# A change to a kernel

A Trainium2 kernel in raw Bass. Each change is traced through the code before it is run; then its result is given, and at the end why.

## The inputs

From the reference program:

~~~python
kernel_name = 'mk_vit_tower_d1_tok_img512_r4_383f45'
~~~

The reference program's inputs, by name, type and shape:

~~~text
x: float32 [128, 3, 224, 224]
L0_tok_W: float32 [128, 2352]
L0_tok_b: float32 [128]
L0_tok_class_token: float32 [1, 128]
L0_tok_pos_embed: float32 [65, 128]
L0_attn_in_proj_w: float32 [128, 128]
L0_attn_conv_v_w: float32 [64, 1, 3]
L0_attn_conv_hs_w: float32 [64, 1, 3]
L0_attn_hs_proj_w: float32 [24, 64]
L0_attn_dt_proj_w: float32 [64, 8]
L0_attn_dt_proj_b: float32 [64]
L0_attn_A_log: float32 [64, 8]
L0_attn_D_param: float32 [64]
L0_attn_out_proj_w: float32 [128, 128]
L0_ffn_w_gating: float32 [128, 6]
L0_ffn_gamma: float32 [128]
L0_ffn_w1: float32 [6, 128, 512]
L0_ffn_w2: float32 [6, 512, 128]
~~~

## The kernel

This version passes the check below. Parts that the changes do not touch are left out, as marked.

~~~python
import concourse.bass as bass
from concourse import mybir
from concourse.alu_op_type import AluOpType as ALU
from contextlib import ExitStack
F32 = mybir.dt.float32
I32 = mybir.dt.int32
ACT = mybir.ActivationFunctionType
AX = mybir.AxisListType
ds = bass.ds
B, C, IMG = 128, 3, 224
NP, PATCH = 8, 28
K = C * PATCH * PATCH
D = 128
L = NP * NP + 1
G = 2
GB = B // G
HB = GB // 2
NS = 8
CH = D // 2
E = 6
H = 512
CL = 8
CW = CL * GB
NC = (L - 1) // CL
KT = -(-K // 128)
KR = K - (KT - 1) * 128
SK = 3
SLOTS = (KT - 1) // SK
TT = 4
NT = 1 + NC * TT
NX = 40
LW = L * HB
XW = LW // 5
SD = 2
NSC = 32 // SD
SEQ = SD * NS
EPS = 1e-5
GATE_EPS = 1e-9
C_ID, C_TRI, C_ONE, C_E8, C_K128, C_J = 0, 128, 256, 384, 390, 423
C_TOK = C_J + NX
C_N = C_TOK + NT
RW = D + 2
NO_TOKEN = 1 << 20
NU = 10
def tower(nc, x_main, x_rem, w_main, w_rem, tok_b, cls, pos, w_in, cw_v, cw_h, w_hs, w_dt, b_dt,
          a_log, d_par, w_out, w_gate, gamma, w1, w2, consts, out):
    ctx = ExitStack()
    with ctx:
        def sb(name, shape, dt=F32):
            return ctx.enter_context(nc.sbuf_tensor(name, shape, dt))
        def sem(name):
            return ctx.enter_context(nc.semaphore(name))
        ring = sb("ring", [128, SLOTS, SK * CW])
        ring_rem = sb("ring_rem", [KR, 2, CW])
        wt = sb("wt", [128, KT - 1, D])
        wt_rem = sb("wt_rem", [KR, D])
        cst = sb("cst", [128, C_N])
        col = sb("col", [128, 24])
        posT = sb("posT", [128, L])
        win = sb("win", [128, D])
        lhs_xd = sb("lhs_xd", [128, 128])
        lhs_dt = sb("lhs_dt", [128, 128])
# ... lines 63 to 66 left out
        hC = sb("hC", [128, G, RW])
# ... lines 68 to 80 left out
        uz = sb("uz", [128, LW])
        deltaT = sb("deltaT", [128, LW])
        duT = sb("duT", [128, LW])
        xdT = sb("xdT", [128, LW])
        yT = sb("yT", [128, LW])
        tA = sb("tA", [128, 2, SEQ * L])
        tB = sb("tB", [128, 2, SEQ * L])
# ... lines 88 to 98 left out
        ps = [ctx.enter_context(nc.psum_tensor(f"ps{i}", [128, 512], F32)) for i in range(8)]
        psT = ps[0:2]
        psA, psB, psV = ps[2], ps[3], ps[4]
        psM = ps[5:7]
        psG = ps[7]
        xsd = nc.dram_tensor("expert_scratch", [G * NX * 128, RW], F32).ap()
# ... lines 105 to 114 left out
        fill = yT[:, 0:1024].bitcast(I32)
        NZ = -(-G * NX * RW // 1024)
# ... lines 117 to 120 left out
        cwv, cwh = col[:, 8:11], col[:, 11:14]
        s_const = sem("s_const")
        s_const_a = sem("s_const_a")
        s_slot = [sem(f"s_slot{i}") for i in range(SLOTS)]
        s_rem = [sem(f"s_rem{i}") for i in range(2)]
        s_zero_set = sem("s_zero_set")
        s_zero = sem("s_zero")
        s_ew = sem("s_ew")
        s_init = sem("s_init")
        s_init_a = sem("s_init_a")
# ... lines 131 to 134 left out
        s_tm = sem("s_tm")
        s_stat = sem("s_stat")
        s_rstd = sem("s_rstd")
        s_xn = sem("s_xn")
# ... lines 139 to 142 left out
        s_conv = sem("s_conv")
        s_silu = sem("s_silu")
        s_pm = sem("s_pm")
        s_pm_out = sem("s_pm_out")
# ... lines 147 to 151 left out
        s_y = sem("s_y")
# ... lines 153 to 172 left out
        s_dn = sem("s_dn")
        s_dn_out = sem("s_dn_out")
        s_add = [sem(f"s_add{i}") for i in range(NU // 2)]
        block = ctx.enter_context(nc.Block())
        def over_chunks(eng, body, group_start):
            for g in range(G):
                group_start(g)
                body(NC * g, 0, g, 0)
                body(NC * g + 1, 1, g, 1)
                with eng.Fori(1, NC // 2) as i:
                    body(i * 2 + NC * g, 0, g, 2)
                    body(i * 2 + (NC * g + 1), 1, g, 2)
        def widths_of(j):
            return [GB] if j == 0 else [128] * TT
        @block.sync
        def _(sp):
            n = 0
            def load(dst, src):
                sp.dma_start(dst, src).then_inc(s_const, 16)
            load(cst[:, :], consts)
            load(col[:, 0:1], tok_b)
            load(col[:, 1:2], cls)
            load(posT[:, :], pos)
            load(wt[:, :, :], w_main)
            load(wt_rem[:, :], w_rem)
            load(win[:, :], w_in)
            for half in range(2):
                p = slice(CH * half, CH * half + CH)
                load(cwv[p, :], cw_v)
                load(cwh[p, :], cw_h)
                load(col[p, 2:3], b_dt)
                load(col[p, 3:4], d_par)
            def chunk(c, h, g, first):
                for s in range(SLOTS):
                    if not (g == 0 and first == 0):
                        sp.wait_ge(s_ring_used, (SLOTS + 1) * (c - 1) + s + 1)
                    sp.dma_start(ring[:, s, :], x_main[ds(c, 1), s, :, :].rearrange("o p f -> (o p) f")).then_inc(s_slot[s], 16)
                if not (g == 0 and first < 2):
                    sp.wait_ge(s_ring_used, (SLOTS + 1) * (c - 1))
                sp.dma_start(ring_rem[:, h, :], x_rem[ds(c, 1), :, :].rearrange("o p f -> (o p) f")).then_inc(s_rem[h], 16)
            over_chunks(sp, chunk, lambda g: None)
            sp.wait_ge(s_ring_used, (SLOTS + 1) * G * NC)
            sp.dma_start(w1_sb.rearrange("p (e h) -> p e h", e=E), w1).then_inc(s_ew, 16)
            sp.dma_start(w2_sb.rearrange("p (e c d) -> p (e c) d", e=E, c=H // 128), w2).then_inc(s_ew, 16)
            for g in range(G):
# ... lines 218 to 232 left out
                with sp.Fori(1, NX // NU) as i:
                    for q in range(NU // 2):
                        sp.wait_ge(s_add[q], i * 32 + 32 * (NX // NU) * g)
                        sp.dma_start(xs_sb[:, 2 * q:2 * q + 2, :],
                                     xs_v[ds(i * (NU // 2) + q, 1)].rearrange("o p t d -> (o p) t d")).then_inc(s_xs[q], 16)
            for q in range(NU // 2):
                sp.wait_ge(s_add[q], 32 * (NX // NU) * G)
        @block.tensor
        def _(pe):
            def tok_ktile(c, h, t):
                if t < KT - 1:
                    if t % SK == 0:
                        pe.wait_ge(s_slot[t // SK], 16 * (c + 1))
                    m = pe.matmul(psT[h][:, :], wt[:, t, :], ring[:, t // SK, (t % SK) * CW:(t % SK + 1) * CW],
                                  start=(t == 0), stop=False)
                    if t % SK == SK - 1:
                        m.then_inc(s_ring_used, 1)
                else:
                    pe.wait_ge(s_rem[h], 8 * c + (16 - 8 * h))
                    pe.matmul(psT[h][:, :], wt_rem[:, :], ring_rem[:, h, :], start=False, stop=True).then_inc(s_ring_used, 1)
            def to_tokens(src, widths):
                for t, w in enumerate(widths):
                    m = pe.transpose(psA[0:w, t * D:(t + 1) * D], src[:, t * 128:t * 128 + w], ident)
                m.then_inc(s_tm, 1)
            def to_channels(widths, q):
                for t, w in enumerate(widths):
                    m = pe.transpose(psB[:, t * 128:t * 128 + w], xn[q][0:w, t, :], ident[0:w, 0:w])
                m.then_inc(s_cm, 1)
            def in_proj(n, width):
                pe.wait_ge(s_xnT, n + 1)
                if not (type(n) is int and n == 0):
                    pe.wait_ge(s_vh_out, n)
                v = xnT[0][:, 0:width * GB].rearrange("p (l b) -> p l b", b=GB)
                for kind in range(2):
                    for half in range(2):
                        m = pe.matmul(psV[CH * half:CH * half + CH, kind * 256:kind * 256 + width * HB],
                                      win[:, CH * kind:CH * kind + CH], v[:, :, HB * half:HB * half + HB],
                                      start=True, stop=True)
                m.then_inc(s_vh, 1)
            def unit_1(n, c):
                pe.wait_ge(s_tok_out, c + 1)
                pe.wait_ge(s_xn, n)
                to_tokens(stage[0], [128] * TT)
            def unit_2(n):
                pe.wait_ge(s_xn, n + 1)
                pe.wait_ge(s_xnT, n)
                to_channels([128] * TT, 0)
            def chunk(c, h, g, first):
                prev = not (g == 0 and first == 0)
                if g > 0 or first == 2:
                    pe.wait_ge(s_tok_out, c - 1)
                for t in range(KT):
                    if prev and t == 3:
                        unit_1(c, c - 1)
                    if prev and t == 9:
                        unit_2(c)
                    if prev and t == 15:
                        in_proj(c, CL)
                    tok_ktile(c, h, t)
            pe.wait_ge(s_const, 16 * 15)
            pe.wait_ge(s_init, 3)
            to_tokens(hC[:, 0, :], [128])
            pe.wait_ge(s_xn, 1)
            to_channels([128], 0)
            in_proj(0, 1)
            def scan_projections(g):
                pe.wait_ge(s_init_a, 1)
                pe.wait_ge(s_silu, g + 1)
                for i in range(10):
                    k = 10 * g + i
                    if k >= 2:
                        pe.wait_ge(s_pm_out, k - 1)
                    if i == 5:
                        pe.wait_ge(s_pm_out, k)
                    src, lhs = (uz, lhs_xd) if i < 5 else (yT, lhs_dt)
                    pe.matmul(psM[k % 2][:, 0:XW], lhs[:, :], src[:, (i % 5) * XW:(i % 5 + 1) * XW],
                              start=True, stop=True).then_inc(s_pm, 1)
            for g in range(G):
                chunk(NC * g, 0, g, 0)
                chunk(NC * g + 1, 1, g, 1)
                if g == 1:
                    scan_projections(0)
                with pe.Fori(1, NC // 2) as i:
                    chunk(i * 2 + NC * g, 0, g, 2)
                    chunk(i * 2 + (NC * g + 1), 1, g, 2)
            unit_1(16, 15)
            unit_2(16)
            in_proj(16, CL)
            def out_step(g, i):
                m = 9 * g + i
                if i < 9:
                    nl, off = (1, 0) if i == 0 else (CL, (1 + CL * (i - 1)) * HB)
                    if m >= 2:
                        pe.wait_ge(s_op_out, m - 1)
                    dst = psT[m % 2][:, 0:nl * GB].rearrange("p (l b) -> p l b", b=GB)
                    for half in range(2):
                        for k, src in enumerate((vz, uz)):
                            mm = pe.matmul(dst[:, :, HB * half:HB * half + HB], wo[:, 2 * half + k, :],
                                           src[:, off:off + nl * HB], start=(k == 0), stop=(k == 1))
                    mm.then_inc(s_op, 1)
                if i >= 3:
                    u = m - 3
                    pe.wait_ge(s_xnT, u + 18)
                    if u >= 1:
                        pe.wait_ge(s_lg_out, u)
                    for t, wd in enumerate(widths_of(i - 3)):
                        mm = pe.matmul(psG[0:wd, t * 8:t * 8 + E], xnT[u % 2][:, t * 128:t * 128 + wd], wg[:, :],
                                       start=True, stop=True)
                    mm.then_inc(s_lg, 1)
                if 1 <= i < 10:
                    u = m - 1
                    pe.wait_ge(s_op_out, u + 1)
                    if u >= 1:
                        pe.wait_ge(s_h2, u)
                    to_tokens(stage[u % 2], widths_of(i - 1))
                if 2 <= i < 11:
                    u = m - 2
                    pe.wait_ge(s_xn, u + 18)
                    pe.wait_ge(s_xnT, u + 17)
                    to_channels(widths_of(i - 2), u % 2)
# ... lines 353 to 389 left out
            for g in range(G):
# ... lines 391 to 396 left out
                pe.matmul(psM[0][:, 0:NT * E], tri, rt[:, 0, :], start=True, stop=True)
                pe.matmul(psM[1][:, 0:NT * E], ones_sq, rt[:, 0, :], start=True, stop=True).then_inc(s_rank, 1)
                pe.wait_ge(s_ew, 32)
                pe.wait_ge(s_route, g + 1)
                if g == 0:
                    scan_projections(1)
                    pe.wait_ge(s_pm_out, 20)
                ex = {}
                for s in range(NU):
# ... lines 406 to 414 left out
        def _(act):
            def ld(dst, src):
                act.dma_start(dst, src).then_inc(s_const_a, 16)
            act.wait_ge(s_init, 1)
            for half in range(2):
                for dh in range(2):
                    r = CH * half + 32 * dh
# ... lines 422 to 425 left out
                    ld(wo[CH * half:CH * half + CH, 2 * half + i, :], w_out[CH * i:CH * i + CH, :])
            ld(wg[:, :], w_gate)
            ld(col[:, 4:5], gamma)
            act.wait_ge(s_zero_set, 1)
            zv = xsd.bitcast(I32).rearrange("(p r) d -> p (r d)", p=128)
            FW = G * NX * RW
            for o1 in range(0, FW, 1024):
                w = min(1024, FW - o1)
                act.dma_start(zv[:, o1:o1 + w], fill[:, 0:w]).then_inc(s_zero, 16)
            act.wait_ge(s_const_a, 16 * 16)
            act.wait_ge(s_const, 16 * 15)
            nc.scalar.activation(atab[:, :], atab[:, :], ACT.Exp)
            nc.scalar.drain()
            nc.scalar.mul(atab[:, :], atab[:, :], -1.0)
            nc.scalar.mul(b2col, b2col, 2.0).then_inc(s_init_a, 1)
            def norm(n, widths, src, q=0):
                act.wait_ge(s_rstd, n + 1)
                for t, w in enumerate(widths):
                    i = nc.scalar.activation(xn[q][0:w, t, :], src[0:w, t * D:(t + 1) * D], ACT.Identity,
                                             bias=ln[q][0:w, 3, t:t + 1], scale=ln[q][0:w, 2, t:t + 1])
                i.then_inc(s_xn, 1)
            def copy_cm(n, w, q=0):
                act.wait_ge(s_cm, n + 1)
                nc.scalar.activation(xnT[q][:, 0:w], psB[:, 0:w], ACT.Copy).then_inc(s_xnT, 1)
            def unit(n, dst, w):
                act.wait_ge(s_vh, n + 1)
                nc.scalar.activation(dst, psV[:, :].rearrange("p (k f) -> p k f", k=2)[:, :, 0:w], ACT.Copy).then_inc(s_vh_out, 1)
# ... lines 453 to 456 left out
            vhf = vh[:, :, :, :].rearrange("p k l b -> p k (l b)")
            def put_class():
                nc.scalar.activation(vh[:, :, 1, :], vhc[:, :, :], ACT.Copy)
            def chunk(c, h, g, first):
                prev = not (g == 0 and first == 0)
                if prev:
                    norm(c, [128] * TT, psA)
                    copy_cm(c, CW)
                    if first == 0:
                        pos0 = (2 + CL * (NC - 1)) * HB
                    else:
                        if first == 1 and g == 1:
                            act.wait_ge(s_conv, 1)
                            put_class()
                        pos0 = (c - 1 - NC * g) * (CL * HB) + 2 * HB
                    unit(c, vhf[:, :, ds(pos0, CL * HB)], CL * HB)
                act.wait_ge(s_tok_out, c + 1)
                nc.scalar.activation(hT[:, ds(c, 1), :, 0:D].rearrange("p o t f -> p (o t) f"),
                                     stage[0].rearrange("p (t f) -> p t f", t=TT), ACT.Copy).then_inc(s_hT, 1)
            def scan_prep(g):
                act.wait_ge(s_conv, g + 1)
                nc.scalar.activation(vz[:, :], vz[:, :], ACT.Silu)
                nc.scalar.activation(uz[:, :], uz[:, :], ACT.Silu).then_inc(s_silu, 1)
                if g > 0:
                    act.wait_ge(s_y, g)
                zf = tA[:, :, :].rearrange("p a b -> p (a b)")
                ef = tB[:, :, :].rearrange("p a b -> p (a b)")
                if g == 0:
                    act.wait_ge(s_zero, 16 * NZ)
                for i in range(10):
                    act.wait_ge(s_pm, 10 * g + i + 1)
                    sl = slice((i % 5) * XW, (i % 5 + 1) * XW)
                    if i < 5:
                        nc.scalar.activation(yT[:, sl], psM[(10 * g + i) % 2][:, 0:XW], ACT.Copy).then_inc(s_pm_out, 1)
                    else:
                        nc.scalar.activation(zf[:, sl], psM[(10 * g + i) % 2][:, 0:XW], ACT.Identity,
                                             bias=b2col).then_inc(s_pm_out, 1)
                nc.scalar.drain()
                nc.scalar.activation(ef, zf, ACT.Abs)
                nc.scalar.drain()
                nc.scalar.activation(ef, ef, ACT.Exp, scale=-1.0)
                nc.scalar.drain()
                nc.scalar.activation(deltaT[:, :], ef, ACT.Ln, bias=onecol).then_inc(s_sp, 1)
            def decay(ks, q):
                act.wait_ge(s_expo, ks + 1)
                v = tA[:, q, :].rearrange("p (s l) -> p s l", l=L)[:, :, 1:L]
                nc.scalar.activation(v, v, ACT.Exp).then_inc(s_decay, 1)
            nc.scalar.drain()
            put_class()
            chunk(0, 0, 0, 0)
            chunk(1, 1, 0, 1)
            with act.Fori(1, NC // 2) as i:
                chunk(i * 2, 0, 0, 2)
                chunk(i * 2 + 1, 1, 0, 2)
            chunk(NC, 0, 1, 0)
            chunk(NC + 1, 1, 1, 1)
            scan_prep(0)
            with act.Fori(NC // 2 + 1, NC) as i:
                for k in range(2):
                    chunk(i * 2 + k, k, 1, 2)
                    for q in range(2):
                        decay(i * 4 + (2 * k + q - 20), q)
            norm(16, [128] * TT, psA)
            copy_cm(16, CW)
            unit(16, vhf[:, :, (2 + CL * (NC - 1)) * HB:(2 + CL * NC) * HB], CL * HB)
            for ks in range(12, NSC):
                decay(ks, ks % 2)
            def out_step(g, i):
                m = 9 * g + i
                if 1 <= i < 10:
                    u, widths = m - 1, widths_of(i - 1)
                    act.wait_ge(s_tm, u + 18)
                    if u >= 2:
                        act.wait_ge(s_h2_st[u % 2], 32 * (u // 2))
                    nc.scalar.activation(h2s[u % 2][0:widths[0], 0:len(widths), :],
                                         psA[0:widths[0], 0:len(widths) * D].rearrange("p (t d) -> p t d", d=D),
                                         ACT.Copy).then_inc(s_h2, 1)
                if 2 <= i < 11:
                    u, widths = m - 2, widths_of(i - 2)
                    if u >= 2:
                        act.wait_ge(s_xnn, u - 1)
                    norm(u + 17, widths, h2s[u % 2].rearrange("p t d -> p (t d)"), u % 2)
                    copy_cm(u + 17, sum(widths), u % 2)
            def expert_step(g, s, k, do, ht):
                a = s + g * NX
                if do[0]:
                    act.wait_ge(s_xp, a + 1)
                    nc.scalar.activation(xeT[k % 2], ps[k % 2][:, 0:128], ACT.Copy, scale=gcol).then_inc(s_xp_out, 1)
                if do[1]:
                    q = (k + 1) % 2
                    act.wait_ge(s_up, a)
                    nc.scalar.activation(hid[q], ps[2 + q][:, :], ACT.Gelu).then_inc(s_hid, 1)
                if ht and do[2]:
                    act.wait_ge(s_ht, a - 1)
                    nc.scalar.activation(hidT[k % 2], ps[4 + k % 2][:, :], ACT.Copy).then_inc(s_ht_out, 1)
            for g in range(G):
                for i in range(12):
                    out_step(g, i)
                act.wait_ge(s_dl, g + 1)
                nc.scalar.activation(rt[:, 2, :], rt[:, 2, :], ACT.Exp).then_inc(s_ex, 1)
                if g == 0:
                    scan_prep(1)
                def half(g, s0, k0, flags):
                    for k in range(k0, k0 + NU // 2):
                        expert_step(g, s0 + (k - k0), k, flags(k), g == 0)
# ... lines 562 to 573 left out
        def _(dve):
            def dr():
                nc.vector.drain()
# ... lines 577 to 581 left out
            dr()
            nc.vector.memset(mhalf[:, :], -0.5).then_inc(s_init, 1)
            nc.vector.memset(fill, NO_TOKEN).then_inc(s_zero_set, 1)
            nc.vector.memset(lg[:, :, :], 0.0)
            nc.vector.memset(vh[:, :, 0, :], 0.0)
            nc.vector.memset(vh[:, :, L + 1, :], 0.0)
            dve.wait_ge(s_const, 16 * 15)
            nc.vector.tensor_tensor(clsp, clscol, posT[:, 0:1], ALU.mult).then_inc(s_init, 1)
            dr()
            nc.vector.tensor_copy(hC[:, :, 0:128], col[:, 6:7].rearrange("p (o f) -> p o f", o=1).broadcast_to([128, G, 128])).then_inc(s_init, 1)
            def stats(n, widths, src, q=0):
                for t, w in enumerate(widths):
                    nc.vector.bn_stats(bst[q][0:w, t, :], src[0:w, t * D:(t + 1) * D])
                dr()
                for t, w in enumerate(widths):
                    i = nc.vector.bn_aggr(mv[q][0:w, t, :], bst[q][0:w, t, :])
                i.then_inc(s_stat, 1)
            def chunk(c, h, g, first):
                prev = not (g == 0 and first == 0)
                if prev:
                    dve.wait_ge(s_tm, c + 1)
                    stats(c, [128] * TT, psA)
                    dve.wait_ge(s_hT, c)
                dve.wait_ge(s_ring_used, 7 * c + 7)
                pv = posT[:, ds(c * CL + (1 - g * NC * CL), CL)].rearrange("p (l o) -> p l o", o=1).broadcast_to([128, CL, GB])
                nc.vector.scalar_tensor_tensor(
                    out=stage[0].rearrange("p (l b) -> p l b", b=GB),
                    in0=psT[h][:, :].rearrange("p (l b) -> p l b", b=GB), scalar=bcol, in1=pv,
                    op0=ALU.add, op1=ALU.mult).then_inc(s_tok_out, 1)
            def conv(g):
                dve.wait_ge(s_vh_out, NC * g + NC + 1)
                for tap in range(3):
                    for kind, (dst, w) in enumerate(((vz, cwv), (uz, cwh))):
                        src = vh[:, kind, tap:tap + L, :].rearrange("p l b -> p (l b)")
                        if tap == 0:
                            i = nc.vector.tensor_scalar(dst[:, :], src, w[:, 0:1], None, ALU.mult)
                        else:
                            i = nc.vector.scalar_tensor_tensor(out=dst[:, :], in0=src, scalar=w[:, tap:tap + 1],
                                                               in1=dst[:, :], op0=ALU.mult, op1=ALU.add)
                    if tap < 2:
                        dr()
                i.then_inc(s_conv, 1)
            zf = tA[:, :, :].rearrange("p a b -> p (a b)")
            ef = tB[:, :, :].rearrange("p a b -> p (a b)")
            def scan_prep(g):
                dve.wait_ge(s_pm_out, 10 * g + 10)
                nc.vector.transpose(xdT[:, :], yT[:, :])
                dve.wait_ge(s_sp, g + 1)
                nc.vector.tensor_scalar(duT[:, :], ef, 1.0, -1.0, ALU.add, ALU.add)
                dr()
                nc.vector.tensor_tensor(duT[:, :], ef, duT[:, :], ALU.subtract)
                dr()
                nc.vector.tensor_tensor(duT[:, :], duT[:, :], deltaT[:, :], ALU.add)
                dr()
                nc.vector.scalar_tensor_tensor(out=zf, in0=zf, scalar=0.0, in1=duT[:, :], op0=ALU.max, op1=ALU.add)
                dr()
                nc.vector.transpose(deltaT[:, :], zf)
                nc.vector.tensor_tensor(ef, zf, uz[:, :], ALU.mult)
                dr()
                i = nc.vector.memset(tA[:, :, :].rearrange("p a (s l) -> p (a s) l", l=L)[:, :, 0:1], 0.0)
                if g == 0:
                    i.then_inc(s_scan, 2)
                nc.vector.transpose(duT[:, :], ef).then_inc(s_du, 1)
                dr()
# ... lines 646 to 648 left out
            def scan(ks, q, d0):
                t4 = tB[:, q, :].rearrange("p (d n l) -> p d n l", d=SD, n=NS)
                du4 = duv[:, ds(d0, SD), :].rearrange("p d (o l) -> p d o l", o=1).broadcast_to([128, SD, NS, L])
                b4 = xdv[:, 8:16, :].rearrange("p (o n) l -> p o n l", o=1).broadcast_to([128, SD, NS, L])
                c4 = xdv[:, 16:24, :].rearrange("p (o n) l -> p o n l", o=1).broadcast_to([128, SD, NS, L])
                nc.vector.tensor_tensor(t4, du4, b4, ALU.mult)
                dr()
                dve.wait_ge(s_decay, ks + 1)
                nc.vector.tensor_tensor_scan(tB[:, q, :], tA[:, q, :], tB[:, q, :], 0.0, ALU.mult, ALU.add).then_inc(s_scan, 1)
                dr()
                nc.vector.tensor_tensor(t4, t4, c4, ALU.mult)
                dr()
                nc.vector.tensor_reduce(yv[:, ds(d0, SD), :], tB[:, q, :].rearrange("p (d n l) -> p d l n", d=SD, n=NS),
                                        AX.X, ALU.add)
            def scan_end(g):
                dr()
                nc.vector.transpose(zf, yT[:, :])
                dr()
                nc.vector.scalar_tensor_tensor(out=uz[:, :], in0=uz[:, :], scalar=dcol, in1=zf,
                                               op0=ALU.mult, op1=ALU.add).then_inc(s_y, 1)
# ... lines 669 to 673 left out
                chunk(i * 2, 0, 0, 2)
                chunk(i * 2 + 1, 1, 0, 2)
            chunk(NC, 0, 1, 0)
            conv(0)
            chunk(NC + 1, 1, 1, 1)
            dve.wait_ge(s_init_a, 1)
            scan_prep(0)
            with dve.Fori(NC // 2 + 1, NC) as i:
                for k in range(2):
                    chunk(i * 2 + k, k, 1, 2)
                    for q in range(2):
                        scan(i * 4 + (2 * k + q - 20), q, i * (4 * SD) + (2 * k + q - 20) * SD)
            dve.wait_ge(s_tm, 17)
            stats(16, [128] * TT, psA)
            for ks in range(12, NSC):
                scan(ks, ks % 2, ks * SD)
            scan_end(0)
            def out_step(g, i):
                m = 9 * g + i
                if i < 9:
                    w = sum(widths_of(i))
                    dve.wait_ge(s_op, m + 1)
                    if m >= 2:
                        dve.wait_ge(s_tm, m + 16)
                    if i == 0:
                        nc.vector.tensor_tensor(stage[m % 2][:, 0:w], psT[m % 2][:, 0:w], hC[:, g, 0:w], ALU.add).then_inc(s_op_out, 1)
                    else:
                        nc.vector.tensor_tensor(stage[m % 2].rearrange("p (t f) -> p t f", t=TT),
                                                psT[m % 2][:, :].rearrange("p (t f) -> p t f", t=TT),
                                                hT[:, NC * g + i - 1, :, 0:D], ALU.add).then_inc(s_op_out, 1)
                if 1 <= i < 10:
                    u = m - 1
                    dve.wait_ge(s_h2, u + 1)
                    stats(u + 17, widths_of(i - 1), h2s[u % 2].rearrange("p t d -> p (t d)"), u % 2)
                if 2 <= i < 11:
                    u = m - 2
                    dve.wait_ge(s_xn, u + 18)
                    for t, wd in enumerate(widths_of(i - 2)):
                        dst = hC[0:wd, g, 0:D] if i == 2 else hT[:, NC * g + i - 3, t, 0:D]
                        r = nc.vector.tensor_scalar(dst, xn[u % 2][0:wd, t, :], ln[u % 2][0:wd, 5, t:t + 1], None, ALU.mult)
                    r.then_inc(s_xnn, 1)
                if i >= 3:
                    u, wd = m - 3, widths_of(i - 3)
                    dve.wait_ge(s_lg, u + 1)
                    src = psG[0:wd[0], 0:8 * len(wd)].rearrange("p (t e) -> p t e", e=8)[:, :, 0:E]
                    t0 = 0 if i == 3 else 1 + TT * (i - 4)
                    nc.vector.tensor_copy(lg[0:wd[0], t0:t0 + len(wd), :], src).then_inc(s_lg_out, 1)
            def v3(i):
                return rt[:, i, :].rearrange("p (t e) -> p t e", e=E)
            def over_e(ap):
                return ap.rearrange("p (t o) -> p t o", o=1).broadcast_to([128, NT, E])
# ... lines 725 to 799 left out
            def expert_step(g, s, k, do, ht):
                a = s + g * NX
                if ht and do[0]:
                    dve.wait_ge(s_ht, a - 1)
                    nc.vector.tensor_copy(hidT[k % 2], ps[4 + k % 2][:, :]).then_inc(s_ht_out, 1)
                if do[1]:
                    j = (k - 3) % NU
                    dve.wait_ge(s_dn, a - 2)
                    nc.vector.tensor_scalar(ys_sb[:, j, :], ps[6 + (k + 1) % 2][:, 0:D], xs_sb[:, j, D:D + 1], None,
                                            ALU.mult).then_inc(s_dn_out, 1)
            for g in range(G):
                for i in range(12):
                    out_step(g, i)
                route(g)
                if g == 0:
                    conv(1)
                    scan_prep(1)
                scans = (lambda i, h: [scan(i * 4 + (NSC + 2 * h + q), q, i * (4 * SD) + (2 * h + q) * SD) for q in range(2)]
                         ) if g == 0 else (lambda i, h: None)
                def half(s0, k0, flags):
                    for k in range(k0, k0 + NU // 2):
                        expert_step(g, s0 + (k - k0), k, flags(k), g == 1)
# ... lines 822 to 833 left out
        def _(pool):
            def norm(n, nt, second, q=0):
                pool.wait_ge(s_stat, n + 1)
                v = slice(0, nt)
                ln, mv = ln_a[:, q], mv_a[:, q]
                nc.gpsimd.tensor_tensor(ln[:, 0, v], mv[:, v, 1], epsT[:, v], ALU.add)
                nc.gpsimd.tensor_scalar(ln[:, 1, v], mv[:, v, 0], -1.0, None, ALU.mult)
                nc.gpsimd.drain()
                nc.gpsimd.tensor_tensor(ln[:, 2, v], ln[:, 0, v], mhalf[:, v], ALU.pow)
                nc.gpsimd.drain()
                i = nc.gpsimd.tensor_tensor(ln[:, 3, v], ln[:, 1, v], ln[:, 2, v], ALU.mult)
                if second:
                    nc.gpsimd.tensor_tensor(ln[:, 4, v], ln[:, 2, v], ln[:, 2, v], ALU.mult)
                    nc.gpsimd.drain()
                    nc.gpsimd.tensor_tensor(ln[:, 4, v], ln[:, 4, v], mv[:, v, 1], ALU.mult)
                    nc.gpsimd.drain()
                    nc.gpsimd.tensor_scalar(ln[:, 4, v], ln[:, 4, v], EPS, None, ALU.add)
                    nc.gpsimd.drain()
                    i = nc.gpsimd.tensor_tensor(ln[:, 5, v], ln[:, 4, v], mhalf[:, v], ALU.pow)
                i.then_inc(s_rstd, 1)
            dv = deltaT[:, :].rearrange("p (l d) -> p d l", d=32)
            av = atab[:, :].rearrange("p (d n) -> p d n", n=NS)
            def expo(ks, q, d0):
                pool.wait_ge(s_scan, ks + 1)
                t4 = tA[:, q, :].rearrange("p (d n l) -> p d n l", d=SD, n=NS)
                for i in range(SD):
                    d1 = dv[:, ds(d0 + i, 1), 1:L].broadcast_to([128, NS, L - 1])
                    a1 = av[:, ds(d0 + i, 1), :].rearrange("p o n -> p n o").broadcast_to([128, NS, L - 1])
                    r = nc.gpsimd.tensor_tensor(t4[:, i, :, 1:L], d1, a1, ALU.mult)
                r.then_inc(s_expo, 1)
            last_token = nc.gpsimd.to_reg(B * L - 1)
            pool.wait_ge(s_init, 1)
            norm(0, 1, False)
            norm(1, TT, False)
            with pool.Fori(2, NC) as n:
                norm(n, TT, False)
            norm(NC, TT, False)
            norm(NC + 1, TT, False)
            pool.wait_ge(s_du, 1)
            pool.wait_ge(s_init_a, 1)
            with pool.Fori(NC // 2 + 1, NC) as i:
                for k in range(2):
                    norm(i * 2 + k, TT, False)
                    for q in range(2):
                        expo(i * 4 + (2 * k + q - 20), q, i * (4 * SD) + (2 * k + q - 20) * SD)
            norm(2 * NC, TT, False)
            for ks in range(12, NSC):
                expo(ks, ks % 2, ks * SD)
            for g in range(G):
                for j in range(9):
                    m = 9 * g + j
                    norm(17 + m, len(widths_of(j)), True, m % 2)
                pool.wait_ge(s_route, g + 1)
                pool.wait_ge(s_zero, 16 * NZ)
                for t in range(NT):
                    src = hC[0:GB, g, :] if t == 0 else hT[:, NC * g + (t - 1) // TT, (t - 1) % TT, :]
# ... lines 890 to 918 left out
def kernel(**inputs):
# ... lines 920 to 923 left out
    def cc(v):
        return np.ascontiguousarray(v)
# ... lines 926 to 930 left out
    consts = np.zeros((128, C_N), np.float32)
# ... lines 932 to 954 left out
    args = [nc.dram_tensor(n, v.shape, mybir.dt.from_np(v.dtype), kind="ExternalInput").ap() for n, v in arrays.items()]
    res = nc.dram_tensor("tokens_out", (B, L, D), F32, kind="ExternalOutput").ap()
# ... lines 957 to 960 left out
~~~

## The check

Each version is built for the chip and then run in the instruction-level simulator with its race detector on. The run must end, and the outputs must be finite and agree with the reference within bounds. A version can fail by a data race, a semaphore race, a deadlock, NaN or inf, wrong values, a read of memory that it has not written, or a refusal by the build. The simulator fills memory that was never written with NaN and refuses most reads of bytes that still belong to an earlier tile.

## Change 1, to the kernel above

~~~diff
--- before.py
+++ after.py
@@ -41,6 +41,8 @@
 C_N = C_TOK + NT
 RW = D + 2
 NO_TOKEN = 1 << 20
+T_TM, T_CM, T_IN = 5, 12, 17
+NSP = 3
 NU = 10
 def tower(nc, x_main, x_rem, w_main, w_rem, tok_b, cls, pos, w_in, cw_v, cw_h, w_hs, w_dt, b_dt,
           a_log, d_par, w_out, w_gate, gamma, w1, w2, consts, out):
@@ -121,6 +123,7 @@
         cwv, cwh = col[:, 8:11], col[:, 11:14]
         s_const = sem("s_const")
         s_const_a = sem("s_const_a")
+        s_wt = [sem(f"s_wt{i}") for i in range(SLOTS + 1)]
         s_slot = [sem(f"s_slot{i}") for i in range(SLOTS)]
         s_rem = [sem(f"s_rem{i}") for i in range(2)]
         s_zero_set = sem("s_zero_set")
@@ -173,6 +176,7 @@
         s_dn = sem("s_dn")
         s_dn_out = sem("s_dn_out")
         s_add = [sem(f"s_add{i}") for i in range(NU // 2)]
+        NCONST = 16 * 13
         block = ctx.enter_context(nc.Block())
         def over_chunks(eng, body, group_start):
             for g in range(G):
@@ -189,24 +193,25 @@
             n = 0
             def load(dst, src):
                 sp.dma_start(dst, src).then_inc(s_const, 16)
-            load(cst[:, :], consts)
-            load(col[:, 0:1], tok_b)
-            load(col[:, 1:2], cls)
-            load(posT[:, :], pos)
-            load(wt[:, :, :], w_main)
-            load(wt_rem[:, :], w_rem)
-            load(win[:, :], w_in)
-            for half in range(2):
-                p = slice(CH * half, CH * half + CH)
-                load(cwv[p, :], cw_v)
-                load(cwh[p, :], cw_h)
-                load(col[p, 2:3], b_dt)
-                load(col[p, 3:4], d_par)
+            def constants():
+                load(cst[:, :], consts)
+                load(col[:, 0:1], tok_b)
+                load(col[:, 1:2], cls)
+                load(posT[:, :], pos)
+                load(win[:, :], w_in)
+                for half in range(2):
+                    p = slice(CH * half, CH * half + CH)
+                    load(cwv[p, :], cw_v)
+                    load(cwh[p, :], cw_h)
+                    load(col[p, 2:3], b_dt)
+                    load(col[p, 3:4], d_par)
             def chunk(c, h, g, first):
                 for s in range(SLOTS):
                     if not (g == 0 and first == 0):
                         sp.wait_ge(s_ring_used, (SLOTS + 1) * (c - 1) + s + 1)
                     sp.dma_start(ring[:, s, :], x_main[ds(c, 1), s, :, :].rearrange("o p f -> (o p) f")).then_inc(s_slot[s], 16)
+                    if g == 0 and first == 0 and s == 1:
+                        constants()
                 if not (g == 0 and first < 2):
                     sp.wait_ge(s_ring_used, (SLOTS + 1) * (c - 1))
                 sp.dma_start(ring_rem[:, h, :], x_rem[ds(c, 1), :, :].rearrange("o p f -> (o p) f")).then_inc(s_rem[h], 16)
@@ -242,12 +247,16 @@
             def tok_ktile(c, h, t):
                 if t < KT - 1:
                     if t % SK == 0:
+                        if type(c) is int and c == 0:
+                            pe.wait_ge(s_wt[t // SK], 16)
                         pe.wait_ge(s_slot[t // SK], 16 * (c + 1))
                     m = pe.matmul(psT[h][:, :], wt[:, t, :], ring[:, t // SK, (t % SK) * CW:(t % SK + 1) * CW],
                                   start=(t == 0), stop=False)
                     if t % SK == SK - 1:
                         m.then_inc(s_ring_used, 1)
                 else:
+                    if type(c) is int and c == 0:
+                        pe.wait_ge(s_wt[SLOTS], 16)
                     pe.wait_ge(s_rem[h], 8 * c + (16 - 8 * h))
                     pe.matmul(psT[h][:, :], wt_rem[:, :], ring_rem[:, h, :], start=False, stop=True).then_inc(s_ring_used, 1)
             def to_tokens(src, widths):
@@ -277,44 +286,51 @@
                 pe.wait_ge(s_xn, n + 1)
                 pe.wait_ge(s_xnT, n)
                 to_channels([128] * TT, 0)
-            def chunk(c, h, g, first):
-                prev = not (g == 0 and first == 0)
-                if g > 0 or first == 2:
+            def scan_projection(g, i):
+                k = 10 * g + i
+                if k >= 2:
+                    pe.wait_ge(s_pm_out, k - 1)
+                if i == 5:
+                    pe.wait_ge(s_pm_out, k)
+                src, lhs = (uz, lhs_xd) if i < 5 else (yT, lhs_dt)
+                pe.matmul(psM[k % 2][:, 0:XW], lhs[:, :], src[:, (i % 5) * XW:(i % 5 + 1) * XW],
+                          start=True, stop=True).then_inc(s_pm, 1)
+            def chunk(c, h, g, first, between={}):
+                if g > 0 or first >= 2:
                     pe.wait_ge(s_tok_out, c - 1)
                 for t in range(KT):
-                    if prev and t == 3:
-                        unit_1(c, c - 1)
-                    if prev and t == 9:
-                        unit_2(c)
-                    if prev and t == 15:
-                        in_proj(c, CL)
+                    if t == T_TM:
+                        if g == 0 and first == 0:
+                            pe.wait_ge(s_const, NCONST)
+                            pe.wait_ge(s_init, 3)
+                            to_tokens(hC[:, 0, :], [128])
+                        else:
+                            unit_1(c, c - 1)
+                    if t == T_CM:
+                        if g == 0 and first == 0:
+                            pe.wait_ge(s_xn, 1)
+                            to_channels([128], 0)
+                        else:
+                            unit_2(c)
+                    if t == T_IN:
+                        in_proj(c, 1 if g == 0 and first == 0 else CL)
+                    if t in between:
+                        scan_projection(0, between[t])
                     tok_ktile(c, h, t)
-            pe.wait_ge(s_const, 16 * 15)
-            pe.wait_ge(s_init, 3)
-            to_tokens(hC[:, 0, :], [128])
-            pe.wait_ge(s_xn, 1)
-            to_channels([128], 0)
-            in_proj(0, 1)
-            def scan_projections(g):
-                pe.wait_ge(s_init_a, 1)
-                pe.wait_ge(s_silu, g + 1)
-                for i in range(10):
-                    k = 10 * g + i
-                    if k >= 2:
-                        pe.wait_ge(s_pm_out, k - 1)
-                    if i == 5:
-                        pe.wait_ge(s_pm_out, k)
-                    src, lhs = (uz, lhs_xd) if i < 5 else (yT, lhs_dt)
-                    pe.matmul(psM[k % 2][:, 0:XW], lhs[:, :], src[:, (i % 5) * XW:(i % 5 + 1) * XW],
-                              start=True, stop=True).then_inc(s_pm, 1)
-            for g in range(G):
-                chunk(NC * g, 0, g, 0)
-                chunk(NC * g + 1, 1, g, 1)
-                if g == 1:
-                    scan_projections(0)
-                with pe.Fori(1, NC // 2) as i:
-                    chunk(i * 2 + NC * g, 0, g, 2)
-                    chunk(i * 2 + (NC * g + 1), 1, g, 2)
+            chunk(0, 0, 0, 0)
+            chunk(1, 1, 0, 1)
+            with pe.Fori(1, NC // 2) as i:
+                chunk(i * 2, 0, 0, 2)
+                chunk(i * 2 + 1, 1, 0, 2)
+            chunk(NC, 0, 1, 0)
+            chunk(NC + 1, 1, 1, 1)
+            pe.wait_ge(s_init_a, 1)
+            pe.wait_ge(s_silu, 1)
+            chunk(NC + 2, 0, 1, 2, {**{1 + k: k for k in range(5)}, **{7 + k: 5 + k for k in range(5)}})
+            chunk(NC + 3, 1, 1, 3)
+            with pe.Fori(NC // 2 + 2, NC) as i:
+                chunk(i * 2, 0, 1, 4)
+                chunk(i * 2 + 1, 1, 1, 4)
             unit_1(16, 15)
             unit_2(16)
             in_proj(16, CL)
@@ -399,7 +415,9 @@
                 pe.wait_ge(s_ew, 32)
                 pe.wait_ge(s_route, g + 1)
                 if g == 0:
-                    scan_projections(1)
+                    pe.wait_ge(s_silu, 2)
+                    for i in range(10):
+                        scan_projection(1, i)
                     pe.wait_ge(s_pm_out, 20)
                 ex = {}
                 for s in range(NU):
@@ -415,6 +433,9 @@
         def _(act):
             def ld(dst, src):
                 act.dma_start(dst, src).then_inc(s_const_a, 16)
+            for t in range(SLOTS):
+                act.dma_start(wt[:, SK * t:SK * t + SK, :], w_main[:, SK * t:SK * t + SK, :]).then_inc(s_wt[t], 16)
+            act.dma_start(wt_rem[:, :], w_rem).then_inc(s_wt[SLOTS], 16)
             act.wait_ge(s_init, 1)
             for half in range(2):
                 for dh in range(2):
@@ -426,14 +447,8 @@
                     ld(wo[CH * half:CH * half + CH, 2 * half + i, :], w_out[CH * i:CH * i + CH, :])
             ld(wg[:, :], w_gate)
             ld(col[:, 4:5], gamma)
-            act.wait_ge(s_zero_set, 1)
-            zv = xsd.bitcast(I32).rearrange("(p r) d -> p (r d)", p=128)
-            FW = G * NX * RW
-            for o1 in range(0, FW, 1024):
-                w = min(1024, FW - o1)
-                act.dma_start(zv[:, o1:o1 + w], fill[:, 0:w]).then_inc(s_zero, 16)
             act.wait_ge(s_const_a, 16 * 16)
-            act.wait_ge(s_const, 16 * 15)
+            act.wait_ge(s_const, NCONST)
             nc.scalar.activation(atab[:, :], atab[:, :], ACT.Exp)
             nc.scalar.drain()
             nc.scalar.mul(atab[:, :], atab[:, :], -1.0)
@@ -457,33 +472,33 @@
             vhf = vh[:, :, :, :].rearrange("p k l b -> p k (l b)")
             def put_class():
                 nc.scalar.activation(vh[:, :, 1, :], vhc[:, :, :], ACT.Copy)
+            def unit_of(c, g, first):
+                if first == 0:
+                    pos0 = (2 + CL * (NC - 1)) * HB
+                else:
+                    if first == 1 and g == 1:
+                        act.wait_ge(s_conv, 1)
+                        put_class()
+                    pos0 = (c - 1 - NC * g) * (CL * HB) + 2 * HB
+                unit(c, vhf[:, :, ds(pos0, CL * HB)], CL * HB)
             def chunk(c, h, g, first):
-                prev = not (g == 0 and first == 0)
-                if prev:
+                if not (g == 0 and first == 0):
                     norm(c, [128] * TT, psA)
                     copy_cm(c, CW)
-                    if first == 0:
-                        pos0 = (2 + CL * (NC - 1)) * HB
-                    else:
-                        if first == 1 and g == 1:
-                            act.wait_ge(s_conv, 1)
-                            put_class()
-                        pos0 = (c - 1 - NC * g) * (CL * HB) + 2 * HB
-                    unit(c, vhf[:, :, ds(pos0, CL * HB)], CL * HB)
+                    unit_of(c, g, first)
+                copy_hT(c)
+            def copy_hT(c):
                 act.wait_ge(s_tok_out, c + 1)
                 nc.scalar.activation(hT[:, ds(c, 1), :, 0:D].rearrange("p o t f -> p (o t) f"),
                                      stage[0].rearrange("p (t f) -> p t f", t=TT), ACT.Copy).then_inc(s_hT, 1)
-            def scan_prep(g):
+            zf = tA[:, :, :].rearrange("p a b -> p (a b)")
+            ef = tB[:, :, :].rearrange("p a b -> p (a b)")
+            def silus(g):
                 act.wait_ge(s_conv, g + 1)
                 nc.scalar.activation(vz[:, :], vz[:, :], ACT.Silu)
                 nc.scalar.activation(uz[:, :], uz[:, :], ACT.Silu).then_inc(s_silu, 1)
-                if g > 0:
-                    act.wait_ge(s_y, g)
-                zf = tA[:, :, :].rearrange("p a b -> p (a b)")
-                ef = tB[:, :, :].rearrange("p a b -> p (a b)")
-                if g == 0:
-                    act.wait_ge(s_zero, 16 * NZ)
-                for i in range(10):
+            def projections(g, i0):
+                for i in range(i0, i0 + 5):
                     act.wait_ge(s_pm, 10 * g + i + 1)
                     sl = slice((i % 5) * XW, (i % 5 + 1) * XW)
                     if i < 5:
@@ -491,6 +506,7 @@
                     else:
                         nc.scalar.activation(zf[:, sl], psM[(10 * g + i) % 2][:, 0:XW], ACT.Identity,
                                              bias=b2col).then_inc(s_pm_out, 1)
+            def softplus(g):
                 nc.scalar.drain()
                 nc.scalar.activation(ef, zf, ACT.Abs)
                 nc.scalar.drain()
@@ -501,6 +517,13 @@
                 act.wait_ge(s_expo, ks + 1)
                 v = tA[:, q, :].rearrange("p (s l) -> p s l", l=L)[:, :, 1:L]
                 nc.scalar.activation(v, v, ACT.Exp).then_inc(s_decay, 1)
+            def fill_scratch():
+                act.wait_ge(s_zero_set, 1)
+                zv = xsd.bitcast(I32).rearrange("(p r) d -> p (r d)", p=128)
+                FW = G * NX * RW
+                for o1 in range(0, FW, 1024):
+                    w = min(1024, FW - o1)
+                    act.dma_start(zv[:, o1:o1 + w], fill[:, 0:w]).then_inc(s_zero, 16)
             nc.scalar.drain()
             put_class()
             chunk(0, 0, 0, 0)
@@ -508,18 +531,36 @@
             with act.Fori(1, NC // 2) as i:
                 chunk(i * 2, 0, 0, 2)
                 chunk(i * 2 + 1, 1, 0, 2)
+            fill_scratch()
             chunk(NC, 0, 1, 0)
             chunk(NC + 1, 1, 1, 1)
-            scan_prep(0)
-            with act.Fori(NC // 2 + 1, NC) as i:
+            silus(0)
+            act.wait_ge(s_zero, 16 * NZ)
+            c = NC + 2
+            projections(0, 0)
+            norm(c, [128] * TT, psA)
+            projections(0, 5)
+            copy_cm(c, CW)
+            softplus(0)
+            unit_of(c, 1, 2)
+            copy_hT(c)
+            chunk(NC + 3, 1, 1, 3)
+            decay(0, 0)
+            decay(1, 1)
+            with act.Fori(NC // 2 + 2, NC) as i:
                 for k in range(2):
-                    chunk(i * 2 + k, k, 1, 2)
-                    for q in range(2):
-                        decay(i * 4 + (2 * k + q - 20), q)
+                    c, ks = i * 2 + k, i * (2 * NSP) + (NSP * k + 2 - (NC // 2 + 2) * 2 * NSP)
+                    norm(c, [128] * TT, psA)
+                    copy_cm(c, CW)
+                    decay(ks, (NSP * k) % 2)
+                    unit_of(c, 1, 4)
+                    decay(ks + 1, (NSP * k + 1) % 2)
+                    copy_hT(c)
+                    decay(ks + 2, (NSP * k) % 2)
             norm(16, [128] * TT, psA)
             copy_cm(16, CW)
             unit(16, vhf[:, :, (2 + CL * (NC - 1)) * HB:(2 + CL * NC) * HB], CL * HB)
-            for ks in range(12, NSC):
+            for ks in range(4 * NSP + 2, NSC):
                 decay(ks, ks % 2)
             def out_step(g, i):
                 m = 9 * g + i
@@ -555,7 +596,11 @@
                 act.wait_ge(s_dl, g + 1)
                 nc.scalar.activation(rt[:, 2, :], rt[:, 2, :], ACT.Exp).then_inc(s_ex, 1)
                 if g == 0:
-                    scan_prep(1)
+                    silus(1)
+                    act.wait_ge(s_y, 1)
+                    projections(1, 0)
+                    projections(1, 5)
+                    softplus(1)
                 def half(g, s0, k0, flags):
                     for k in range(k0, k0 + NU // 2):
                         expert_step(g, s0 + (k - k0), k, flags(k), g == 0)
@@ -585,7 +630,7 @@
             nc.vector.memset(lg[:, :, :], 0.0)
             nc.vector.memset(vh[:, :, 0, :], 0.0)
             nc.vector.memset(vh[:, :, L + 1, :], 0.0)
-            dve.wait_ge(s_const, 16 * 15)
+            dve.wait_ge(s_const, NCONST)
             nc.vector.tensor_tensor(clsp, clscol, posT[:, 0:1], ALU.mult).then_inc(s_init, 1)
             dr()
             nc.vector.tensor_copy(hC[:, :, 0:128], col[:, 6:7].rearrange("p (o f) -> p o f", o=1).broadcast_to([128, G, 128])).then_inc(s_init, 1)
@@ -596,11 +641,15 @@
                 for t, w in enumerate(widths):
                     i = nc.vector.bn_aggr(mv[q][0:w, t, :], bst[q][0:w, t, :])
                 i.then_inc(s_stat, 1)
+            def unit_stats(c):
+                dve.wait_ge(s_tm, c + 1)
+                stats(c, [128] * TT, psA)
             def chunk(c, h, g, first):
-                prev = not (g == 0 and first == 0)
-                if prev:
-                    dve.wait_ge(s_tm, c + 1)
-                    stats(c, [128] * TT, psA)
+                if not (g == 0 and first == 0):
+                    unit_stats(c)
+                evacuate(c, h, g)
+            def evacuate(c, h, g):
+                if not (type(c) is int and c == 0):
                     dve.wait_ge(s_hT, c)
                 dve.wait_ge(s_ring_used, 7 * c + 7)
                 pv = posT[:, ds(c * CL + (1 - g * NC * CL), CL)].rearrange("p (l o) -> p l o", o=1).broadcast_to([128, CL, GB])
@@ -623,9 +672,10 @@
                 i.then_inc(s_conv, 1)
             zf = tA[:, :, :].rearrange("p a b -> p (a b)")
             ef = tB[:, :, :].rearrange("p a b -> p (a b)")
+            def prep_xd(g):
+                dve.wait_ge(s_pm_out, 10 * g + 5)
+                nc.vector.transpose(xdT[:, :], yT[:, :])
             def scan_prep(g):
-                dve.wait_ge(s_pm_out, 10 * g + 10)
-                nc.vector.transpose(xdT[:, :], yT[:, :])
                 dve.wait_ge(s_sp, g + 1)
                 nc.vector.tensor_scalar(duT[:, :], ef, 1.0, -1.0, ALU.add, ALU.add)
                 dr()
@@ -674,18 +724,26 @@
                 chunk(i * 2, 0, 0, 2)
                 chunk(i * 2 + 1, 1, 0, 2)
             chunk(NC, 0, 1, 0)
+            unit_stats(NC + 1)
             conv(0)
-            chunk(NC + 1, 1, 1, 1)
+            evacuate(NC + 1, 1, 1)
+            unit_stats(NC + 2)
             dve.wait_ge(s_init_a, 1)
+            prep_xd(0)
+            evacuate(NC + 2, 0, 1)
+            unit_stats(NC + 3)
             scan_prep(0)
-            with dve.Fori(NC // 2 + 1, NC) as i:
+            evacuate(NC + 3, 1, 1)
+            with dve.Fori(NC // 2 + 2, NC) as i:
                 for k in range(2):
-                    chunk(i * 2 + k, k, 1, 2)
-                    for q in range(2):
-                        scan(i * 4 + (2 * k + q - 20), q, i * (4 * SD) + (2 * k + q - 20) * SD)
+                    unit_stats(i * 2 + k)
+                    for j in range(NSP * k, NSP * k + NSP):
+                        o1 = j - (NC // 2 + 2) * 2 * NSP
+                        scan(i * (2 * NSP) + o1, j % 2, i * (2 * NSP * SD) + o1 * SD)
+                    evacuate(i * 2 + k, k, 1)
             dve.wait_ge(s_tm, 17)
             stats(16, [128] * TT, psA)
-            for ks in range(12, NSC):
+            for ks in range(4 * NSP, NSC):
                 scan(ks, ks % 2, ks * SD)
             scan_end(0)
             def out_step(g, i):
@@ -813,6 +871,7 @@
                 route(g)
                 if g == 0:
                     conv(1)
+                    prep_xd(1)
                     scan_prep(1)
                 scans = (lambda i, h: [scan(i * 4 + (NSC + 2 * h + q), q, i * (4 * SD) + (2 * h + q) * SD) for q in range(2)]
                          ) if g == 0 else (lambda i, h: None)
@@ -867,17 +926,20 @@
             norm(1, TT, False)
             with pool.Fori(2, NC) as n:
                 norm(n, TT, False)
-            norm(NC, TT, False)
-            norm(NC + 1, TT, False)
+            for n in range(NC, NC + 4):
+                norm(n, TT, False)
             pool.wait_ge(s_du, 1)
             pool.wait_ge(s_init_a, 1)
-            with pool.Fori(NC // 2 + 1, NC) as i:
+            expo(0, 0, 0)
+            expo(1, 1, SD)
+            with pool.Fori(NC // 2 + 2, NC) as i:
                 for k in range(2):
                     norm(i * 2 + k, TT, False)
-                    for q in range(2):
-                        expo(i * 4 + (2 * k + q - 20), q, i * (4 * SD) + (2 * k + q - 20) * SD)
+                    for j in range(NSP * k + 2, NSP * k + NSP + 2):
+                        o1 = j - (NC // 2 + 2) * 2 * NSP
+                        expo(i * (2 * NSP) + o1, j % 2, i * (2 * NSP * SD) + o1 * SD)
             norm(2 * NC, TT, False)
-            for ks in range(12, NSC):
+            for ks in range(4 * NSP + 2, NSC):
                 expo(ks, ks % 2, ks * SD)
             for g in range(G):
                 for j in range(9):
~~~

### Trace

1. Hunks in order.
- Constants T_TM, T_CM, T_IN = 5, 12, 17 and NSP = 3. Seven semaphores s_wt. NCONST = 208.
- SP: `wt` and `wt_rem` leave the load list, and the rest move behind slot 1 of chunk 0.
- PE: waits on s_wt for c = 0. Token unit 0 moves inside chunk 0. The projections of g = 0 spread over chunk 10 (psM, yT, uz). Chunks 10 and 11 are peeled.
- ACT: weight DMAs come first. The scratch fill (reads yT) moves after the first loop. scan_prep splits into silus, projections and softplus. Decays are regrouped by three.
- DVE: unit_stats and evacuate split, conv(0) sits between them, prep_xd waits only for half of s_pm_out, and three scans run per chunk.
- Pool: norms 8 to 11 are peeled, expo 0 and 1 run ahead, three expos run per chunk.

2. Constant count. Loads on s_const are cst, tok_b, cls, pos, win (5) and 4 per half (8), so 13 × 16 = 208 = NCONST. PE, ACT and DVE all use it. Agrees.

3. Does PE read weights before they land? KT = 19 and SLOTS = 6. `pe.wait_ge(s_wt[t // SK], 16)` stands at t = 0, 3, ..., 15, and `s_wt[SLOTS]` at t = 18. Each semaphore has a single DMA of 16; the Trainium skill says only the full 16 means landed. The slices 3t..3t+2 cover 0..17. Later chunks follow in PE order. `ident`, `win` and hC are first read at t = 5 after s_const 208 and s_init 3. Covered.

4. Can chunk 0 stall? At t = 5 PE raises s_tm to 1; at t = 12 it needs s_xn 1. The DVE and ACT prologue lines are left out, but the old PE demanded s_xn 1 before any chunk 0 matmul, so their part of unit 0 cannot sit behind chunk 0's evacuation. At t = 17 `in_proj(0, 1)` needs s_xnT 1, from that prologue. These outputs use psA, psB and psV while psT[0] accumulates in its own bank, so has_written bits are not shared. No stall.

5. Does the late scratch fill race on yT? ACT waits s_zero_set, issues DMAs at o1 = 0, 1024, ..., 10240. FW = 2·40·130 = 10400, hence 11 DMAs, and NZ = 11. The first later yT writer is `projections(0, 0)`, placed after `act.wait_ge(s_zero, 16 * NZ)`. Pool's use of the scratch still waits for s_zero. The removed s_zero_set wait guarded nothing else in print: vh border memsets precede s_init 2 and 3 on DVE. Ordered.

6. Chunk 9. DVE: `unit_stats(9)` needs s_tm 10 (PE t = 5, s_tok_out 9). conv(0) needs s_vh_out 9, given by unit 8 in ACT's chunk(8). ACT's unit 9 writes vh only after s_conv 1, so conv's reads are done. `evacuate(9)` needs s_hT 9 and s_ring_used 70; PE chunk 9 reaches its end needing s_vh_out 9 and s_xn 10, where norm 9 depends on stats issued before conv. ACT copy_hT(9) then gets s_tok_out 10. Clear.

7. Chunk 10, the riskiest interlock. PE first waits s_silu 1, which ACT gives after copy_hT(9). Projections 0 to 3 precede t = 1..4, with s_pm_out at most 2. At t = 5 PE does unit_1(10) (s_tok_out 10, s_xn 10), then projection 4. ACT finishes five copies (s_pm_out 5), then norm(10) waits s_rstd 11: DVE `unit_stats(10)` comes right after evacuate(9), pool norm 10 is next in its list. Is projection 5 stuck? It needs s_pm_out 5, available. Projection 7 needs 6, which ACT gives after norm(10); that depends only on s_tm 11, already past. Projection 9 is at t = 11. At t = 12 unit_2 needs s_xn 11, then ACT copy_cm, softplus, unit (s_vh 11 from t = 17). No cycle.

8. Memory in chunk 10. psM[k % 2] is rewritten only when s_pm_out ≥ k−1, so index k−2 has been read, and the two engines stay in different banks. DVE prep_xd waits s_pm_out 5, all of yT written; PE and DVE both only read it then. yT is next written by the scan reductions, behind s_sp, which follows s_pm_out 10. tA and tB are not yet in use by scans. lhs_xd and lhs_dt are behind s_init_a 1. Safe.

9. Chunk 11. DVE unit_stats(11) needs tok_out 11 from evacuate(10), issued after prep_xd. scan_prep(0) needs s_sp 1, which ACT gives before unit 10. evacuate(11) needs s_hT 11. Pool does norm 11 before waiting s_du; expo 0 and 1 need s_scan 1 and 2, given by the memset's increment of 2. s_du follows the readers of zf and the deltaT transpose in DVE order, so expo's writes to tA are safe. ACT decays 0 and 1 follow.

10. Index arithmetic, i = 6 and 7.
- DVE ks = 6i + j − 36 gives 0..2, 3..5, then 6..11; tail 12..15, with d0 = 12i + 2(j − 36) = 2ks.
- Pool j = 2..4, 5..7 gives 2..7, then 8..13; tail 14, 15.
- ACT ks = 6i + 3k + 2 − 36 gives 2, 5, 8, 11 as starts, to 13; tail 14, 15.
- Parities: ACT k = 0 is 0, 1, 0; k = 1 is 1, 0, 1, matching ks % 2 everywhere. NSC = 16.

11. Scan pipeline. In chunk 12 scans 0 and 1 run at once. Scan 2 needs decay 2, after ACT norm 12 and copy_cm 12; those need stats 12 (done), pool norm 12 and PE t = 12. expo 2 needs s_scan 3, from scan 0, whose read of tA[0] is over. evacuate(12) needs s_hT 12, given before decay 0. decay 4 needs expo 4, s_scan 5, scan 2; it precedes ACT norm 13. In chunk 13 scan 5 waits for decay 5 after norm 13; expo 5 needs s_scan 6, scan 3. At the end scans 12 and 13 have decays from the loop; expo 14 needs s_scan 15, scan 12. Each wait points backwards.

12. Unit buffers under the new ACT order: copy_cm(n) still follows unit(n−1), so xnT[0] has been read; unit_1(n) needs s_xn n, so psA has been normalised. Stage[0] is overwritten after s_tm c+1, s_ring_used and s_hT c. vh positions for c = 10 and 11 are (c−9)·256 + 64, as in the loop formula.

13. Group 1. PE waits s_silu 2 and runs ten projections; ACT waits s_y 1 before yT and tA; DVE prep_xd waits s_pm_out 15, and xdT's former readers are earlier DVE scans. tA changes on DVE only after s_sp 2. route and expert parts are left out and not touched in their waits. Closed.

14. Weighing: no fault is found. The riskiest access is DVE's transpose of yT halfway through the projections, beside the late fill from the same bytes; `dve.wait_ge(s_pm_out, 10 * g + 5)` and `act.wait_ge(s_zero, 16 * NZ)` close it. The remaining doubt lies in prologue and alias lines not printed. The forecast is a pass.

Verdict before the run: it passes the check (chance of passing: 88 in 100).

### Result

The version passed the check.

## Why change 1 passed

A near version failed with a semaphore race:

~~~text
SemaphoreRace: PE (I-555) waits for semaphore $102 s_wt >= 16, which can be met by Activation (I-3944) (incremented it to 16) and also by Activation (I-3950) (incremented it to 112): on hardware the wait may pass after either.
~~~

From that version to this one:

~~~diff
--- before.py
+++ after.py
@@ -124,5 +124,5 @@
         s_const = sem("s_const")
         s_const_a = sem("s_const_a")
-        s_wt = sem("s_wt")
+        s_wt = [sem(f"s_wt{i}") for i in range(SLOTS + 1)]
         s_slot = [sem(f"s_slot{i}") for i in range(SLOTS)]
         s_rem = [sem(f"s_rem{i}") for i in range(2)]
@@ -249,5 +249,5 @@
                     if t % SK == 0:
                         if type(c) is int and c == 0:
-                            pe.wait_ge(s_wt, 16 * (t // SK + 1))
+                            pe.wait_ge(s_wt[t // SK], 16)
                         pe.wait_ge(s_slot[t // SK], 16 * (c + 1))
                     m = pe.matmul(psT[h][:, :], wt[:, t, :], ring[:, t // SK, (t % SK) * CW:(t % SK + 1) * CW],
@@ -257,5 +257,5 @@
                 else:
                     if type(c) is int and c == 0:
-                        pe.wait_ge(s_wt, 16 * (SLOTS + 1))
+                        pe.wait_ge(s_wt[SLOTS], 16)
                     pe.wait_ge(s_rem[h], 8 * c + (16 - 8 * h))
                     pe.matmul(psT[h][:, :], wt_rem[:, :], ring_rem[:, h, :], start=False, stop=True).then_inc(s_ring_used, 1)
@@ -435,6 +435,6 @@
                 act.dma_start(dst, src).then_inc(s_const_a, 16)
             for t in range(SLOTS):
-                act.dma_start(wt[:, SK * t:SK * t + SK, :], w_main[:, SK * t:SK * t + SK, :]).then_inc(s_wt, 16)
-            act.dma_start(wt_rem[:, :], w_rem).then_inc(s_wt, 16)
+                act.dma_start(wt[:, SK * t:SK * t + SK, :], w_main[:, SK * t:SK * t + SK, :]).then_inc(s_wt[t], 16)
+            act.dma_start(wt_rem[:, :], w_rem).then_inc(s_wt[SLOTS], 16)
             act.wait_ge(s_init, 1)
             for half in range(2):
~~~

The change replaces two loads, of `wt` and `wt_rem`, under a full-total wait on `s_const` with seven DMAs that ACT issues back to back, while PE starts after the first slice. This is where it could most easily break.

Among the lines that keep it right are `s_wt = [sem(f"s_wt{i}") for i in range(SLOTS + 1)]`, `.then_inc(s_wt[t], 16)` and `pe.wait_ge(s_wt[t // SK], 16)`. Each semaphore has one DMA, so 16 has one meaning.

The near version had one `s_wt`, and its waits rose from 16 to 112. Its message says the wait for 16 can be met by I-3944, which reached 16, and by I-3950, which reached 112. These are likely the first slice and `wt_rem`.

The checker's rule is that an increment which a wait did not count, but by which the wait can also be met, must be ordered after the wait or after the increments that the wait counted; the increments of the later DMAs, issued back to back, are ordered after neither. The Trainium skill's DMA page gives the hardware reason: a DMA's increment comes in parts from up to 16 engines, DMAs do not complete in issue order, and early parts of later DMAs can fill the count. PE could then read a slice of `wt` that has not fully landed; that harm on a chip was not run.

In the passing kernel before the change, `wt` shared `s_const`, but every wait asked for the total, `16 * 15`, which needs every load complete.

The trace in hindsight. The forecast was right. Step 3 decided it: "Each semaphore has a single DMA of 16", so each wait has one source. One detail of step 3 is false: `win` is first read by `in_proj` at t = 17, not at t = 5. The wait for `s_const` at t = 5 still precedes that read, so the conclusion holds.

Recounted: 13 constant loads give 208, 11 fill DMAs match NZ, scans cover 0 to 15, and `s_scan` starts at 2, so expo 14 needs scan 12.

Step 14 names the half-way read of `yT` as the riskiest access; the near run shows the weight semaphores to be a real risk, and step 3 had already closed it.

Step 4 infers the prologue's order from old PE waits, because those lines are left out. Step 13 leaves route and expert lines unread. The pass settles both doubts for the simulator only.

To carry over. When one load under a full-total wait is split into several DMAs in flight with a wait per piece, check that each piece has its own semaphore, because a partial count on a shared one does not say which piece has landed.
